# A change to a kernel

A Trainium2 kernel in Tile for eight cores. Each change is traced through the code before it is run; then its result is given, and at the end why.

## The inputs

From the reference program:

~~~python
kernel_name = 'mk_adj_ffn_d1_adj_r2_43191f'
~~~

The reference program's inputs, by name, type and shape, before any split over the cores:

~~~text
x: bfloat16 [2048, 256]
adj: bfloat16 [2048, 2048]
L0_gnn_W_neigh: bfloat16 [256, 256]
L0_gnn_b_neigh: bfloat16 [256]
L0_gnn_W_self: bfloat16 [256, 256]
L0_gnn_b_self: bfloat16 [256]
L0_ffn_Wg: bfloat16 [256, 8]
L0_ffn_bg: bfloat16 [8]
L0_ffn_W1: bfloat16 [8, 256, 1024]
L0_ffn_b1: bfloat16 [8, 1024]
L0_ffn_W2: bfloat16 [8, 1024, 256]
L0_ffn_b2: bfloat16 [8, 256]
~~~

## The kernel

This version passes the check below.

~~~python
import concourse.bass as bass
from concourse import mybir
BF = mybir.dt.bfloat16
F32 = mybir.dt.float32
ALU = mybir.AluOpType
ACT = mybir.ActivationFunctionType
ET = mybir.EngineType
ALL = [list(range(8))]
C0, C1 = 32, 64
H0, H1 = C0 // 16, C1 // 16
HH = H0 + H1
EPS = 1e-5
def input_shard_spec():
    rows = (("core_a", "core_b", "hbm"), None)
    e3 = (("core_a", "core_b", "hbm"), None, None)
    return {"x": rows, "adj": rows, "L0_ffn_W1": e3, "L0_ffn_W2": e3, "L0_ffn_b1": rows}
def kernel(tc, ins, outs):
    nc = tc.nc
    V, S, G, T, Y = nc.vector, nc.scalar, nc.gpsimd, nc.tensor, nc.sync
    with tc.sbuf_pool(name="sbuf", bufs=1) as pool, tc.psum_pool(name="psum", bufs=7) as pp, \
            tc.psum_pool(name="psd", bufs=1) as pd:
        def ps(shape, dt=F32):
            return pp.tile(shape, dt, name="ps", tag="ps")
        def sb(name, shape, dt):
            return pool.tile(shape, dt, name=name)
        hall = [sb(f"hall{t}", [128, 8, 256], BF) for t in range(2)]
        xr = [sb("xr0", [128, 8, 2, C0], BF), sb("xr1", [128, 8, 2, C1], BF)]
        yr = [sb("yr0", [128, H0, 256], BF), sb("yr1", [128, H1, 256], BF)]
        oall = [sb(f"oall{t}", [128, 8, 256], BF) for t in range(2)]
        with tc.collective(replica_groups=ALL, sems=8,
                           shared_outs=[a[:] for a in hall + xr + yr + oall]) as cc, \
                tc.manual_schedule(engines={ET.PE, ET.Activation, ET.DVE, ET.Pool, ET.SP}):
            sems = iter(cc.sems)
            def exchange(dst, src, dep, **kw):
                sem = next(sems)
                inc = cc.remote_dma_broadcast_einops(dst, src, remote_sem=sem, **kw)
                return cc.wait_inc(sem, inc, acquire=[dep])
            wn = sb("wn", [128, 2, 256], BF)
            Y.dma_start(out=wn[:], in_=ins["L0_gnn_W_neigh"].rearrange("(t p) d -> p t d", p=128))
            xs = sb("xs", [128, 2, 256], BF)
            Y.dma_start(out=xs[:], in_=ins["x"].rearrange("(t p) d -> p t d", p=128))
            adj = [sb(f"adj{q}", [128, 2, 512], BF) for q in range(4)]
            av = ins["adj"].rearrange("(t p) j -> p t j", p=128)
            for q in range(4):
                Y.dma_start(out=adj[q][:], in_=av[:, :, q * 512:(q + 1) * 512])
            ws = sb("ws", [128, 2, 256], BF)
            Y.dma_start(out=ws[:], in_=ins["L0_gnn_W_self"].rearrange("(t p) d -> p t d", p=128))
            wg = sb("wg", [128, 2, 8], BF)
            Y.dma_start(out=wg[:], in_=ins["L0_ffn_Wg"].rearrange("(t p) e -> p t e", p=128))
            gb = sb("gb", [2, 256], BF)
            Y.dma_start(out=gb[0:1, :], in_=ins["L0_gnn_b_neigh"][:].unsqueeze(0))
            Y.dma_start(out=gb[1:2, :], in_=ins["L0_gnn_b_self"][:].unsqueeze(0))
            bg = sb("bg", [1, 8], BF)
            Y.dma_start(out=bg[:], in_=ins["L0_ffn_bg"][:].unsqueeze(0))
            b2 = sb("b2", [8, 256], BF)
            Y.dma_start(out=b2[:], in_=ins["L0_ffn_b2"][:, :])
            b1s = sb("b1s", [8, 128], BF)
            Y.dma_start(out=b1s[:], in_=ins["L0_ffn_b1"].rearrange("o (t p) -> (o t) p", p=128))
            epst = sb("epst", [128, 1], F32)
            warm = sb("warm", [128, 512], BF)
            onesm = sb("onesm", [128, 128], BF)
            V.memset(warm[:], 0.0)
            V.memset(epst[:], EPS)
            V.memset(onesm[:], 1.0 / 256)
            dump = sb("dump", [128, 1], F32)
            S.activation(dump[:], epst[:], ACT.Sqrt)
            ident = sb("ident", [128, 128], BF)
            identf = sb("identf", [128, 128], F32)
            ones = sb("ones", [128, 128], BF)
            tri = sb("tri", [128, 128], BF)
            iot = sb("iot", [128, HH, 16], BF)
            G.memset(ones[:], 1.0)
            G.affine_select(out=ident[:], in_=ones[:], compare_op=ALU.is_equal, fill=0.0, base=0,
                            pattern=[[-1, 128]], channel_multiplier=1)
            G.affine_select(out=tri[:], in_=ones[:], compare_op=ALU.is_gt, fill=0.0, base=0,
                            pattern=[[1, 128]], channel_multiplier=-1)
            G.iota(iot[:], [[16, HH], [1, 16]], base=-256, channel_multiplier=0,
                   allow_small_or_imprecise_dtypes=True)
            G.tensor_copy(identf[:], ident[:])
            dps = pd.tile([128, 512], F32, name="dps")
            def busy(n, cols=256):
                for _ in range(n):
                    T.matmul(dps[:, 0:cols], warm[:, 0:128], warm[:, 0:cols], start=True, stop=True)
            busy(12, 128)
            def transposed(dst, src, eng):
                p = ps([128, 2, 256], BF)
                for a in range(2):
                    for b in range(2):
                        T.transpose(p[:, b, a * 128:(a + 1) * 128], src[:, a, b * 128:(b + 1) * 128], ident[:])
                eng(dst[:], p[:])
            def colsum(wT, name):
                p = ps([128, 256])
                for k in range(2):
                    T.matmul(p[:], ones[:], wT[:, k, :], start=k == 0, stop=k == 1)
                c = sb(name, [128, 256], F32)
                S.copy(c[:], p[:])
                return c
            wnT = sb("wnT", [128, 2, 256], BF)
            wsT = sb("wsT", [128, 2, 256], BF)
            xT = sb("xT", [128, 2, 256], BF)
            transposed(wnT, wn, S.copy)
            busy(2, 128)
            transposed(xT, xs, S.copy)
            busy(2, 128)
            sta = sb("sta", [128, 2, 6], F32)
            mva = sb("mva", [128, 2, 2], F32)
            for t in range(2):
                V.bn_stats(sta[:, t, :], xs[:, t, :])
            for t in range(2):
                V.bn_aggr(mva[:, t, :], sta[:, t, :])
            rsa = sb("rsa", [128, 2], F32)
            S.activation(rsa[:], mva[:, :, 1], ACT.Sqrt, bias=epst[:])
            V.reciprocal(rsa[:], rsa[:])
            csn = colsum(wnT, "csn")
            tmp2 = sb("tmp2", [128, 2, 256], F32)
            for t in range(2):
                V.tensor_scalar(tmp2[:, t, :], csn[:], mva[:, t, 0:1], rsa[:, t:t + 1], ALU.mult, ALU.mult)
            g = [sb(f"g{t}", [128, 256], BF) for t in range(2)]
            gp = []
            for t in range(2):
                p = ps([128, 256])
                for k in range(2):
                    T.matmul(p[:], xT[:, k, t * 128:(t + 1) * 128], wnT[:, k, :], start=k == 0, stop=k == 1)
                gp.append(p)
            for t in range(2):
                V.scalar_tensor_tensor(g[t][:], gp[t][:], rsa[:, t:t + 1], tmp2[:, t, :], ALU.mult, ALU.subtract)
                ag = exchange(hall[t][:], g[t][:], hall[t][:], repeat="R p f -> S p R f")
            adjT = [sb(f"adjT{q}", [128, 4, 256], BF) for q in range(4)]
            def adj_block(q, evac):
                p = ps([128, 4, 256], BF)
                for j in range(4):
                    for t in range(2):
                        T.transpose(p[:, j, t * 128:(t + 1) * 128], adj[q][:, t, j * 128:(j + 1) * 128], ident[:])
                evac(adjT[q][:], p[:])
            adj_block(0, V.tensor_copy)
            adj_block(1, S.copy)
            adj_block(2, V.tensor_copy)
            adj_block(3, V.tensor_copy)
            transposed(wsT, ws, S.copy)
            nmr = sb("nmr", [128, 2], F32)
            V.scalar_tensor_tensor(nmr[:], mva[:, :, 0], -1.0, rsa[:], ALU.mult, ALU.mult)
            op = [ps([128, 256]) for _ in range(2)]
            def nsum(i, half, r0=0, r1=8, first=False, last=False):
                for r in range(r0, r1):
                    b = 2 * r + half
                    T.matmul(op[i][:], adjT[b // 4][:, b % 4, i * 128:(i + 1) * 128], hall[half][:, r, :],
                             start=first and r == r0, stop=last and r == r1 - 1)
            css = colsum(wsT, "css")
            bip = ps([128, 256])
            T.matmul(bip[:], ones[0:2, :], gb[:], start=True, stop=True)
            hsv = sb("hsv", [128, 2, 256], F32)
            hs = sb("hs", [128, 2, 256], F32)
            for t in range(2):
                V.scalar_tensor_tensor(hsv[:, t, :], css[:], nmr[:, t:t + 1], bip[:], ALU.mult, ALU.add)
            gps = ps([128, 16])
            T.matmul(gps[:, 0:8], onesm[:], wg[:, 0, :], start=True, stop=False)
            T.matmul(gps[:, 0:8], onesm[:], wg[:, 1, :], start=False, stop=True)
            T.matmul(gps[:, 8:16], ones[0:1, :], bg[:], start=True, stop=True)
            wgc = sb("wgc", [128, 2, 8], F32)
            bgb = sb("bgb", [128, 8], F32)
            for t in range(2):
                V.tensor_tensor(wgc[:, t, :], wg[:, t, :], gps[:, 0:8], ALU.subtract)
            V.tensor_copy(bgb[:], gps[:, 8:16])
            b1p = ps([128, 8], BF)
            T.transpose(b1p[:], b1s[:], ident[0:8, 0:8])
            b1T = sb("b1T", [128, 8], F32)
            V.tensor_copy(b1T[:], b1p[:])
            nsum(0, 0, first=True)
            for t in range(2):
                p = ps([128, 256])
                for k in range(2):
                    T.matmul(p[:], xT[:, k, t * 128:(t + 1) * 128], wsT[:, k, :], start=k == 0, stop=k == 1)
                V.scalar_tensor_tensor(hs[:, t, :], p[:], rsa[:, t:t + 1], hsv[:, t, :], ALU.mult, ALU.add)
            dgp = ps([128, 2])
            for t in range(2):
                for b in range(16):
                    T.matmul(dgp[:, t:t + 1], adjT[b // 4][:, b % 4, t * 128:(t + 1) * 128], ones[:, 0:1],
                             start=b == 0, stop=b == 15)
            deg = sb("deg", [128, 2], F32)
            rdeg = sb("rdeg", [128, 2], F32)
            V.tensor_scalar(deg[:], dgp[:], EPS, None, ALU.add)
            V.reciprocal(rdeg[:], deg[:])
            nsum(0, 1, last=True)
            nsum(1, 0, first=True)
            w1 = sb("w1", [128, 2, 1024], BF)
            w2 = sb("w2", [128, 8, 256], BF)
            for d in (Y.dma_start(out=w1[:], in_=ins["L0_ffn_W1"].rearrange("o (k p) f -> p (o k) f", p=128)),
                      Y.dma_start(out=w2[:], in_=ins["L0_ffn_W2"].rearrange("o (k p) f -> p (o k) f", p=128))):
                tc.add_manual_dep(d.ins, ag.ins.name,
                                  mybir.DependencyInfo(mybir.DependencyClass.Sync, mybir.DependencyReason.DATA),
                                  reason="queue order")
            x1 = [sb(f"x1{t}", [128, 256], F32) for t in range(2)]
            t1 = [sb(f"t1{t}", [128, 256], F32) for t in range(2)]
            xn = [sb(f"xn{t}", [128, 256], BF) for t in range(2)]
            x1T = [sb(f"x1T{t}", [128, 2, 128], F32) for t in range(2)]
            stb = [sb(f"stb{t}", [128, 6], F32) for t in range(2)]
            mvb = [sb(f"mvb{t}", [128, 2], F32) for t in range(2)]
            rsb = [sb(f"rsb{t}", [128, 1], F32) for t in range(2)]
            lg = [sb(f"lg{t}", [128, 8], F32) for t in range(2)]
            m8 = [sb(f"m8{t}", [128, 8], F32) for t in range(2)]
            mk = [sb(f"mk{t}", [128, 8], BF) for t in range(2)]
            pm = [sb(f"pm{t}", [128, 8], F32) for t in range(2)]
            base = sb("base", [128, 8], F32)
            sd = [sb("sd0", [128, HH, 8, 16], BF), sb("sd1", [128, H1, 8, 16], BF)]
            sw = [sb("sw0", [128, HH, 8, 16], BF), sb("sw1", [128, H1, 8, 16], BF)]
            lp = [None, None]
            cp = [None, None]
            def x1_a(t):
                V.scalar_tensor_tensor(t1[t][:], op[t][:], rdeg[:, t:t + 1], hs[:, t, :], ALU.mult, ALU.add)
            def x1_b(t):
                V.scalar_tensor_tensor(x1[t][:], t1[t][:], 0.0, xs[:, t, :], ALU.max, ALU.add)
                p = ps([128, 2, 128])
                for k in range(2):
                    T.transpose(p[:, k, :], x1[t][:, k * 128:(k + 1) * 128], identf[:])
                S.copy(x1T[t][:], p[:])
            def x1_c(t):
                V.bn_stats(stb[t][:], x1[t][:])
                V.bn_aggr(mvb[t][:], stb[t][:])
                S.activation(rsb[t][:], mvb[t][:, 1:2], ACT.Sqrt, bias=epst[:])
            def logits(t):
                lp[t] = ps([128, 8])
                for k in range(2):
                    T.matmul(lp[t][:], x1T[t][:, k, :], wgc[:, k, :], start=k == 0, stop=k == 1)
            def route_a(t):
                V.reciprocal(rsb[t][:], rsb[t][:])
                G.tensor_scalar(xn[t][:], x1[t][:], mvb[t][:, 0:1], rsb[t][:], ALU.subtract, ALU.mult)
            def route_b(t):
                V.scalar_tensor_tensor(lg[t][:], lp[t][:], rsb[t][:], bgb[:], ALU.mult, ALU.add)
                V.max(m8[t][:], lg[t][:])
            def route_c(t):
                V.tensor_scalar(mk[t][:], lg[t][:], m8[t][:, 1:2], None, ALU.is_ge)
                cp[t] = ps([128, 16])
                T.matmul(cp[t][:, 0:8], tri[:], mk[t][:], start=True, stop=True)
                if t == 0:
                    T.matmul(cp[t][:, 8:16], ones[:], mk[t][:], start=True, stop=True)
            def route_d(t):
                V.scalar_tensor_tensor(pm[t][:], mk[t][:], -256.0, cp[t][:, 0:8], ALU.mult, ALU.add)
            def onehot(t, lo, hi):
                off = 0 if t == 0 else 0
                n = hi - lo
                V.tensor_tensor(sd[t][:, lo:hi],
                                iot[:, lo + off:hi + off, :].unsqueeze(2).to_broadcast([128, n, 8, 16]),
                                pm[t][:].unsqueeze(1).unsqueeze(3).to_broadcast([128, n, 8, 16]), ALU.is_equal)
            x1_a(0)
            x1_b(0)
            x1_c(0)
            nsum(1, 1, 0, 4)
            logits(0)
            route_a(0)
            route_b(0)
            route_c(0)
            nsum(1, 1, 4, 8, last=True)
            route_d(0)
            onehot(0, 0, H0)
            x1_a(1)
            x1_b(1)
            xd = [sb("xd0", [128, 8, 2, C0], BF), sb("xd1", [128, 8, 2, C1], BF)]
            def send(i):
                exchange(xr[i][:].rearrange("p r k c -> p r (k c)"), xd[i][:].rearrange("p e k c -> p e (k c)"),
                         xr[i][:], rearrange="R p S f -> S p R f")
            dp0 = [ps([128, 8, C0]) for _ in range(2)]
            for k in range(2):
                T.matmul(dp0[k][:], xn[0][:, k * 128:(k + 1) * 128],
                         sd[0][:, 0:H0].rearrange("p h e c -> p e h c"), start=True, stop=True)
                (S.copy if k else V.tensor_copy)(xd[0][:, :, k, :], dp0[k][:])
            send(0)
            x1_c(1)
            logits(1)
            route_a(1)
            route_b(1)
            route_c(1)
            V.tensor_scalar(base[:], cp[0][:, 8:16], float(C0), 0.0, ALU.subtract, ALU.max)
            route_d(1)
            V.tensor_tensor(pm[1][:], pm[1][:], base[:], ALU.add)
            onehot(1, 0, H1)
            onehot(0, H0, HH)
            busy(4, 128)
            swT = [sb("swT0", [128, HH, 128], BF), sb("swT1", [128, H1, 128], BF)]
            wT = sb("wT", [8, 2, 128], BF)
            y = [sb("y0", [128, H0, 256], BF), sb("y1", [128, H1, 256], BF)]
            hts = [sb("ht0", [128, 8, H0, 8, 16], BF), sb("ht1", [128, 8, H1, 8, 16], BF)]
            wb = [sb(f"wb{t}", [128, 8], BF) for t in range(2)]
            def up(i, f0=0, f1=8):
                hc = (H0, H1)[i]
                for f in range(f0, f1):
                    p = ps([128, 8, hc, 16])
                    for k in range(2):
                        T.matmul(p[:], w1[:, k, f * 128:(f + 1) * 128], xr[i][:, :, k, :], start=k == 0, stop=k == 1)
                    o = hts[i][:, f].rearrange("p h s c -> p s h c")
                    if f % 2 and (i or f > 3):
                        V.tensor_scalar(o, p[:], b1T[:, f:f + 1], 0.0, ALU.add, ALU.max)
                    else:
                        S.activation(o, p[:], ACT.Relu, bias=b1T[:, f:f + 1])
            def down(i):
                for j in range((H0, H1)[i]):
                    p = ps([128, 256])
                    for f in range(8):
                        T.matmul(p[:], hts[i][:, f, j].rearrange("p s c -> p (s c)"), w2[:, f, :],
                                 start=f == 0, stop=f == 7)
                    (S.copy if j % 2 else V.tensor_copy)(y[i][:, j, :], p[:])
            def back(i):
                exchange(yr[i][:], y[i][:], yr[i][:], rearrange="R (S c) h f -> S (R c) h f")
            def dispatch1():
                dp1 = [ps([128, 8, C1]) for _ in range(2)]
                for k in range(2):
                    T.matmul(dp1[k][:], xn[1][:, k * 128:(k + 1) * 128],
                             sd[1][:].rearrange("p h e c -> p e h c"), start=True, stop=False)
                    T.matmul(dp1[k][:], xn[0][:, k * 128:(k + 1) * 128],
                             sd[0][:, H0:HH].rearrange("p h e c -> p e h c"), start=False, stop=True)
                    (S.copy if k else V.tensor_copy)(xd[1][:, :, k, :], dp1[k][:])
                send(1)
            def combine_weights():
                nm = [sb(f"nm{t}", [128, 1], F32) for t in range(2)]
                ex = [sb(f"ex{t}", [128, 8], F32) for t in range(2)]
                em = [sb(f"em{t}", [128, 8], F32) for t in range(2)]
                sm = [sb(f"sm{t}", [128, 1], F32) for t in range(2)]
                for t in range(2):
                    V.tensor_scalar(nm[t][:], m8[t][:, 0:1], -1.0, None, ALU.mult)
                for t in range(2):
                    S.activation(ex[t][:], lg[t][:], ACT.Exp, bias=nm[t][:])
                for t in range(2):
                    V.scalar_tensor_tensor(em[t][:], ex[t][:], 1.0, mk[t][:], ALU.mult, ALU.mult, accum_out=sm[t][:])
                for t in range(2):
                    V.reciprocal(sm[t][:], sm[t][:])
                for t in range(2):
                    V.tensor_scalar(wb[t][:], em[t][:], sm[t][:], None, ALU.mult)
                for t in range(2):
                    n = HH if t == 0 else H1
                    G.tensor_tensor(sw[t][:], sd[t][:], wb[t][:].unsqueeze(1).unsqueeze(3).to_broadcast([128, n, 8, 16]),
                                    ALU.mult)
            def combine_mats():
                for t in range(2):
                    n = HH if t == 0 else H1
                    p = ps([128, n, 128], BF)
                    for i in range(n):
                        T.transpose(p[:, i, :], sw[t][:, i].rearrange("p e c -> p (e c)"), ident[:])
                    S.copy(swT[t][:], p[:])
                    p = ps([8, 128], BF)
                    T.transpose(p[:], wb[t][:], ident[:])
                    V.tensor_copy(wT[:, t, :], p[:])
            up(0, 0, 4)
            dispatch1()
            up(0, 4, 8)
            down(0)
            back(0)
            combine_weights()
            up(1)
            combine_mats()
            down(1)
            back(1)
            o = [sb(f"o{t}", [128, 256], BF) for t in range(2)]
            fp = [ps([128, 256]) for _ in range(2)]
            for t in range(2):
                T.matmul(fp[t][:], wT[:, t, :], b2[:], start=True, stop=False)
            for i in range(H0):
                T.matmul(fp[0][:], swT[0][:, i, :], yr[0][:, i, :], start=False, stop=False)
            busy(8)
            for t in range(2):
                for i in range(H1):
                    T.matmul(fp[t][:], swT[t][:, (H0 if t == 0 else 0) + i, :], yr[1][:, i, :],
                             start=False, stop=i == H1 - 1)
                V.tensor_tensor(o[t][:], fp[t][:], x1[t][:], ALU.add)
                exchange(oall[t][:], o[t][:], oall[t][:], repeat="R p f -> S p R f")
            ov = outs[0].rearrange("(r t p) d -> p r t d", r=8, p=128)
            for t in range(2):
                Y.dma_start(out=ov[:, :, t], in_=oall[t][:])
~~~

## The check

Each version is built for the chip and then run in the instruction-level simulator with its race detector on. The run must end, and the outputs must be finite and agree with the reference within bounds. A version can fail by a data race, a semaphore race, a deadlock, NaN or inf, wrong values, a read of memory that it has not written, or a refusal by the build. The simulator fills memory that was never written with NaN and refuses most reads of bytes that still belong to an earlier tile. Tile gives a tile its slot at its first write; tiles of one tag take their slots in the order in which the code first writes them, while other ready work may be reordered; a deadlock over slots is found when the kernel is built. The race detector takes semaphore waits and drains, with what follows from them, as order. Queue order serves between TensorE's matmuls and transposes, except in the row-tile case below; on another engine it does not order a compute instruction's write after an earlier compute instruction's read, whatever the distance. It also counts as data races, when nothing orders them, two engines on one PSUM bank and 32-partition quadrant, reads included; two matmuls from different row tiles of one tiling mode into one bank and quadrant; and two Pool instructions in which different Q7 cores both read or both write the same 16 partitions, the cores being counted from each operand's start partition. A wait on an engine's compute instruction covers its earlier compute instructions. Most reads of SBUF or PSUM bytes last written under another tensor's name are refused, padding included.

## Change 1, to the kernel above

~~~diff
--- before.py
+++ after.py
@@ -74,9 +74,14 @@
                             pattern=[[-1, 128]], channel_multiplier=1)
             G.affine_select(out=tri[:], in_=ones[:], compare_op=ALU.is_gt, fill=0.0, base=0,
                             pattern=[[1, 128]], channel_multiplier=-1)
+            G.affine_select(out=tri[:], in_=tri[:], compare_op=ALU.not_equal, fill=-256.0, base=0,
+                            pattern=[[1, 128]], channel_multiplier=-1)
             G.iota(iot[:], [[16, HH], [1, 16]], base=-256, channel_multiplier=0,
                    allow_small_or_imprecise_dtypes=True)
             G.tensor_copy(identf[:], ident[:])
+            tie = sb("tie", [128, 8], F32)
+            G.iota(tie[:], [[-1, 8]], base=0, channel_multiplier=0, allow_small_or_imprecise_dtypes=True)
+            G.tensor_scalar(tie[:], tie[:], 1e-6, None, ALU.mult)
             dps = pd.tile([128, 512], F32, name="dps")
             def busy(n, cols=256):
                 for _ in range(n):
@@ -100,8 +105,6 @@
             xT = sb("xT", [128, 2, 256], BF)
             transposed(wnT, wn, S.copy)
             busy(2, 128)
-            transposed(xT, xs, S.copy)
-            busy(2, 128)
             sta = sb("sta", [128, 2, 6], F32)
             mva = sb("mva", [128, 2, 2], F32)
             for t in range(2):
@@ -110,11 +113,10 @@
                 V.bn_aggr(mva[:, t, :], sta[:, t, :])
             rsa = sb("rsa", [128, 2], F32)
             S.activation(rsa[:], mva[:, :, 1], ACT.Sqrt, bias=epst[:])
+            transposed(xT, xs, V.tensor_copy)
             V.reciprocal(rsa[:], rsa[:])
             csn = colsum(wnT, "csn")
             tmp2 = sb("tmp2", [128, 2, 256], F32)
-            for t in range(2):
-                V.tensor_scalar(tmp2[:, t, :], csn[:], mva[:, t, 0:1], rsa[:, t:t + 1], ALU.mult, ALU.mult)
             g = [sb(f"g{t}", [128, 256], BF) for t in range(2)]
             gp = []
             for t in range(2):
@@ -123,20 +125,23 @@
                     T.matmul(p[:], xT[:, k, t * 128:(t + 1) * 128], wnT[:, k, :], start=k == 0, stop=k == 1)
                 gp.append(p)
             for t in range(2):
+                V.tensor_scalar(tmp2[:, t, :], csn[:], mva[:, t, 0:1], rsa[:, t:t + 1], ALU.mult, ALU.mult)
                 V.scalar_tensor_tensor(g[t][:], gp[t][:], rsa[:, t:t + 1], tmp2[:, t, :], ALU.mult, ALU.subtract)
                 ag = exchange(hall[t][:], g[t][:], hall[t][:], repeat="R p f -> S p R f")
             adjT = [sb(f"adjT{q}", [128, 4, 256], BF) for q in range(4)]
-            def adj_block(q, evac):
+            def adj_block(q, *evac):
                 p = ps([128, 4, 256], BF)
                 for j in range(4):
                     for t in range(2):
                         T.transpose(p[:, j, t * 128:(t + 1) * 128], adj[q][:, t, j * 128:(j + 1) * 128], ident[:])
-                evac(adjT[q][:], p[:])
-            adj_block(0, V.tensor_copy)
-            adj_block(1, S.copy)
+                n = 4 // len(evac)
+                for i, ev in enumerate(evac):
+                    ev(adjT[q][:, i * n:(i + 1) * n], p[:, i * n:(i + 1) * n])
+            adj_block(0, S.copy)
+            adj_block(1, V.tensor_copy)
             adj_block(2, V.tensor_copy)
-            adj_block(3, V.tensor_copy)
             transposed(wsT, ws, S.copy)
+            adj_block(3, S.copy, V.tensor_copy)
             nmr = sb("nmr", [128, 2], F32)
             V.scalar_tensor_tensor(nmr[:], mva[:, :, 0], -1.0, rsa[:], ALU.mult, ALU.mult)
             op = [ps([128, 256]) for _ in range(2)]
@@ -152,6 +157,23 @@
             hs = sb("hs", [128, 2, 256], F32)
             for t in range(2):
                 V.scalar_tensor_tensor(hsv[:, t, :], css[:], nmr[:, t:t + 1], bip[:], ALU.mult, ALU.add)
+            dgp = [ps([128, 1]) for _ in range(2)]
+            deg = sb("deg", [128, 2], F32)
+            rdeg = sb("rdeg", [128, 2], F32)
+            def self_mm(t):
+                p = ps([128, 256])
+                for k in range(2):
+                    T.matmul(p[:], xT[:, k, t * 128:(t + 1) * 128], wsT[:, k, :], start=k == 0, stop=k == 1)
+                V.scalar_tensor_tensor(hs[:, t, :], p[:], rsa[:, t:t + 1], hsv[:, t, :], ALU.mult, ALU.add)
+            def degree(t):
+                for b in range(16):
+                    T.matmul(dgp[t][:], adjT[b // 4][:, b % 4, t * 128:(t + 1) * 128], ones[:, 0:1],
+                             start=b == 0, stop=b == 15)
+                V.tensor_scalar(deg[:, t:t + 1], dgp[t][:], EPS, None, ALU.add)
+                V.reciprocal(rdeg[:, t:t + 1], deg[:, t:t + 1])
+            nsum(0, 0, first=True)
+            self_mm(0)
+            degree(0)
             gps = ps([128, 16])
             T.matmul(gps[:, 0:8], onesm[:], wg[:, 0, :], start=True, stop=False)
             T.matmul(gps[:, 0:8], onesm[:], wg[:, 1, :], start=False, stop=True)
@@ -160,28 +182,13 @@
             bgb = sb("bgb", [128, 8], F32)
             for t in range(2):
                 V.tensor_tensor(wgc[:, t, :], wg[:, t, :], gps[:, 0:8], ALU.subtract)
-            V.tensor_copy(bgb[:], gps[:, 8:16])
+            V.tensor_tensor(bgb[:], gps[:, 8:16], tie[:], ALU.add)
+            nsum(0, 1, last=True)
+            nsum(1, 0, first=True)
             b1p = ps([128, 8], BF)
             T.transpose(b1p[:], b1s[:], ident[0:8, 0:8])
             b1T = sb("b1T", [128, 8], F32)
-            V.tensor_copy(b1T[:], b1p[:])
-            nsum(0, 0, first=True)
-            for t in range(2):
-                p = ps([128, 256])
-                for k in range(2):
-                    T.matmul(p[:], xT[:, k, t * 128:(t + 1) * 128], wsT[:, k, :], start=k == 0, stop=k == 1)
-                V.scalar_tensor_tensor(hs[:, t, :], p[:], rsa[:, t:t + 1], hsv[:, t, :], ALU.mult, ALU.add)
-            dgp = ps([128, 2])
-            for t in range(2):
-                for b in range(16):
-                    T.matmul(dgp[:, t:t + 1], adjT[b // 4][:, b % 4, t * 128:(t + 1) * 128], ones[:, 0:1],
-                             start=b == 0, stop=b == 15)
-            deg = sb("deg", [128, 2], F32)
-            rdeg = sb("rdeg", [128, 2], F32)
-            V.tensor_scalar(deg[:], dgp[:], EPS, None, ALU.add)
-            V.reciprocal(rdeg[:], deg[:])
-            nsum(0, 1, last=True)
-            nsum(1, 0, first=True)
+            S.copy(b1T[:], b1p[:])
             w1 = sb("w1", [128, 2, 1024], BF)
             w2 = sb("w2", [128, 8, 256], BF)
             for d in (Y.dma_start(out=w1[:], in_=ins["L0_ffn_W1"].rearrange("o (k p) f -> p (o k) f", p=128)),
@@ -199,8 +206,7 @@
             lg = [sb(f"lg{t}", [128, 8], F32) for t in range(2)]
             m8 = [sb(f"m8{t}", [128, 8], F32) for t in range(2)]
             mk = [sb(f"mk{t}", [128, 8], BF) for t in range(2)]
-            pm = [sb(f"pm{t}", [128, 8], F32) for t in range(2)]
-            base = sb("base", [128, 8], F32)
+            base = sb("base", [128, 8], BF)
             sd = [sb("sd0", [128, HH, 8, 16], BF), sb("sd1", [128, H1, 8, 16], BF)]
             sw = [sb("sw0", [128, HH, 8, 16], BF), sb("sw1", [128, H1, 8, 16], BF)]
             lp = [None, None]
@@ -229,18 +235,19 @@
                 V.max(m8[t][:], lg[t][:])
             def route_c(t):
                 V.tensor_scalar(mk[t][:], lg[t][:], m8[t][:, 1:2], None, ALU.is_ge)
-                cp[t] = ps([128, 16])
-                T.matmul(cp[t][:, 0:8], tri[:], mk[t][:], start=True, stop=True)
+                cp[t] = ps([128, 8])
+                T.matmul(cp[t][:], tri[:], mk[t][:], start=True, stop=t == 0)
                 if t == 0:
-                    T.matmul(cp[t][:, 8:16], ones[:], mk[t][:], start=True, stop=True)
-            def route_d(t):
-                V.scalar_tensor_tensor(pm[t][:], mk[t][:], -256.0, cp[t][:, 0:8], ALU.mult, ALU.add)
+                    cnt = ps([128, 8])
+                    T.matmul(cnt[:], ones[:], mk[t][:], start=True, stop=True)
+                    cp.append(cnt)
+                else:
+                    T.matmul(cp[t][:], ones[0:1, :], base[0:1, :], start=False, stop=True)
             def onehot(t, lo, hi):
-                off = 0 if t == 0 else 0
                 n = hi - lo
                 V.tensor_tensor(sd[t][:, lo:hi],
-                                iot[:, lo + off:hi + off, :].unsqueeze(2).to_broadcast([128, n, 8, 16]),
-                                pm[t][:].unsqueeze(1).unsqueeze(3).to_broadcast([128, n, 8, 16]), ALU.is_equal)
+                                iot[:, lo:hi, :].unsqueeze(2).to_broadcast([128, n, 8, 16]),
+                                cp[t][:].unsqueeze(1).unsqueeze(3).to_broadcast([128, n, 8, 16]), ALU.is_equal)
             x1_a(0)
             x1_b(0)
             x1_c(0)
@@ -248,12 +255,11 @@
             logits(0)
             route_a(0)
             route_b(0)
+            nsum(1, 1, 4, 8, last=True)
             route_c(0)
-            nsum(1, 1, 4, 8, last=True)
-            route_d(0)
             onehot(0, 0, H0)
             x1_a(1)
-            x1_b(1)
+            busy(2, 128)
             xd = [sb("xd0", [128, 8, 2, C0], BF), sb("xd1", [128, 8, 2, C1], BF)]
             def send(i):
                 exchange(xr[i][:].rearrange("p r k c -> p r (k c)"), xd[i][:].rearrange("p e k c -> p e (k c)"),
@@ -264,14 +270,15 @@
                          sd[0][:, 0:H0].rearrange("p h e c -> p e h c"), start=True, stop=True)
                 (S.copy if k else V.tensor_copy)(xd[0][:, :, k, :], dp0[k][:])
             send(0)
+            V.tensor_scalar(base[:], cp[2][:], float(C0), 0.0, ALU.subtract, ALU.max)
+            x1_b(1)
             x1_c(1)
+            busy(4, 128)
             logits(1)
             route_a(1)
             route_b(1)
+            busy(6, 128)
             route_c(1)
-            V.tensor_scalar(base[:], cp[0][:, 8:16], float(C0), 0.0, ALU.subtract, ALU.max)
-            route_d(1)
-            V.tensor_tensor(pm[1][:], pm[1][:], base[:], ALU.add)
             onehot(1, 0, H1)
             onehot(0, H0, HH)
             busy(4, 128)
@@ -334,7 +341,7 @@
                     p = ps([128, n, 128], BF)
                     for i in range(n):
                         T.transpose(p[:, i, :], sw[t][:, i].rearrange("p e c -> p (e c)"), ident[:])
-                    S.copy(swT[t][:], p[:])
+                    (V.tensor_copy if t else S.copy)(swT[t][:], p[:])
                     p = ps([8, 128], BF)
                     T.transpose(p[:], wb[t][:], ident[:])
                     V.tensor_copy(wT[:, t, :], p[:])
@@ -345,16 +352,15 @@
             back(0)
             combine_weights()
             up(1)
-            combine_mats()
             down(1)
             back(1)
+            combine_mats()
             o = [sb(f"o{t}", [128, 256], BF) for t in range(2)]
             fp = [ps([128, 256]) for _ in range(2)]
             for t in range(2):
                 T.matmul(fp[t][:], wT[:, t, :], b2[:], start=True, stop=False)
             for i in range(H0):
                 T.matmul(fp[0][:], swT[0][:, i, :], yr[0][:, i, :], start=False, stop=False)
-            busy(8)
             for t in range(2):
                 for i in range(H1):
                     T.matmul(fp[t][:], swT[t][:, (H0 if t == 0 else 0) + i, :], yr[1][:, i, :],
~~~

### Trace

1. The hunks, in order.
- Constants: a second `affine_select` on `tri` with fill -256; new SBUF tile `tie` [128,8] F32.
- `xT` transposition moves after the Sqrt and is evacuated by DVE; one `busy` goes.
- `tmp2` is now computed inside the `g` loop.
- `adj_block` takes several evacuators; block 3 is split between ACT and DVE; blocks 0 and 1 swap engines.
- `dgp` becomes two [128,1] tiles; new functions `self_mm(t)` and `degree(t)`; the `nsum` calls move.
- `bgb` adds `tie`; the old loops for `hs` and `dgp` go; `b1T` is evacuated by ACT.
- `pm` goes; `base` becomes BF.
- `route_c` makes [128,8] `cp` tiles and a `cnt`; `route_d` goes; `onehot` reads `cp` in PSUM.
- `route_c(0)`, `x1_b(1)` and the `base` line move; `busy` calls are added.
- One `swT` evacuation moves to DVE; `combine_mats` moves after `back(1)`; `busy(8)` goes.

2. `tri`: does the second select keep the prefix sum? The first leaves 1 where column > partition and 0 elsewhere. The second keeps entries where column - partition is not 0 and puts -256 on the diagonal, a value exact in bf16. The matmul with `mk` then gives (earlier tokens) - 256*mk, which is what `route_d` formed in `pm`. An unselected token gives a value from 0 to 127, and `iot` covers -256 upwards for HH = 6 blocks, -256 to -161, so it cannot match. The arithmetic holds. Pool reads and rewrites the same partitions with the same cores, and Tile tracks the dependence.

3. `tie`: iota writes 0 to -7 under that name, then Pool scales it by 1e-6; only `bgb` reads it. `V.tensor_tensor(bgb[:], gps[:, 8:16], tie[:], ALU.add)` has one PSUM input, within the limit of one that the Trainium skill's PSUM page states. The offset of at most 7e-6 adjusts near-ties only.

4. `adj_block(3, S.copy, V.tensor_copy)`: n = 2, so ACT reads p[:, 0:2] and DVE p[:, 2:4]. A tile of 4*256*2 = 2048 bytes is one bank, and the PSUM page says that even two reads in one bank and quadrant collide. Are they ordered? Tile serializes two engines on one bank within a tensor, and a PSUM tile is one tensor, so this closes. The destination halves are disjoint.

5. `xT`, `csn`, `tmp2`: `xs` comes by DMA, `rsa` is written by Sqrt then reciprocal before its first use in the `g` loop, and `csn` is written by `colsum` before. No read precedes its writer.

6. The deleted lines wrote, for t = 0 and t = 1, `hs[:, t, :]`, and for both columns `deg` and `rdeg`. Who writes them now? `self_mm(t)` writes `hs[:, t, :]`; `degree(t)` writes `deg[:, t:t + 1]` and `rdeg[:, t:t + 1]`. The calls printed are
`nsum(0, 0, first=True)`, `self_mm(0)`, `degree(0)`.
After them come `gps`, `wgc`, `bgb`, `nsum(0, 1, last=True)`, `nsum(1, 0, first=True)`, `b1p`. Is there a call with argument 1 elsewhere?

7. The gaps between hunks test this. The hunk at new line 157 has 23 lines, to 179, and the next begins at 182; lines 180 and 181 are the unchanged bias matmul into `gps[:, 8:16]` and the `wgc` tile. That hunk runs to 194; the next begins at 206, and the lines between are the weight DMAs and the `x1` to `rsb` tiles. The hunk from 235 runs to 253, line 254 is the unchanged `nsum(1, 1, 0, 4)`, and the next starts at 255. No unchanged line can call a function that the change introduces, and the added lines call only `self_mm(0)` and `degree(0)`. So the bodies for t = 1 never run.

8. The read: `x1_a(1)` is still called after `onehot(0, 0, H0)`, and executes
`V.scalar_tensor_tensor(t1[t][:], op[t][:], rdeg[:, t:t + 1], hs[:, t, :], ALU.mult, ALU.add)` with t = 1. It reads `rdeg[:, 1:2]`, 4 bytes per partition, and `hs[:, 1, :]`, 1024 bytes per partition. `hs` has only `hs[:, 0, :]` written and `rdeg` only column 0. Each tile is a single allocation under its own name in a pool with bufs=1, so no other write covers those bytes. `dgp[1]` is likewise never written; having no first write it takes no slot, and nothing reads it. The read of unwritten SBUF is certain on every schedule. The fill there is NaN, so `t1[1]` would follow with NaN if the read were let through.

9. Slots of tag `ps`, 7: around the dispatch the live tiles are `cp[0]` (until `onehot(0, H0, HH)`), `cnt` (until `base`), two `dp0`, then the `x1_b(1)` transposes, `lp[1]` and `cp[1]`. `op[1]` is released by `x1_a(1)`, and `dp0` and `cnt` leave before `cp[1]` is needed. That is at most 7. No cycle is visible.

10. `route_c(1)`: `cp[1]` accumulates `tri`·`mk[1]` with start, then `ones[0:1, :]` by `base[0:1, :]` without start. `base` is written by DVE from `cp[2]` after `send(0)`, before `route_c(1)`. `cp = [None, None]` grows by `append(cnt)` on t = 0, so index 2 exists. Counts up to 96 are exact in bf16. `onehot` reads one PSUM operand and one in SBUF, which is legal.

11. Tail: `combine_mats` needs `sw` and `wb`, both from `combine_weights()`, which is still called earlier; `fp` follows and needs `wT` and `swT`, both written. Eight `exchange` calls remain for eight semaphores: two hall, two sends, two backs, two outputs.

12. The routing, PSUM sharing and semaphores close. What remains is the lost t = 1 half of `hs` and `rdeg`, read by `x1_a(1)`. It is met on every schedule, before the second dispatch. The forecast is a failure by a read of memory never written; NaN in the results is the other face of the same fault and ranks second as a label.

Verdict before the run: it reads memory that it has not written, or goes out of bounds (chance of passing: 3 in 100).

### Result

The version read memory that it had not written, or went out of bounds.

~~~text
concourse.bass_interp.WorkerFailure: Worker process crashed during simulation: 2 (exit code 1), 3 (exit code 1), 4 (exit code 1), 5 (exit code 1), 6 (exit code 1), 7 (exit code 1), 8 (exit code 1)
Worker 2 raised RuntimeError: Attempt to read data for sbuf tensor hs_289 (id: 53) accessed memory that's uninitialized
(The other workers' errors are in this exception's `raised`, and on stderr.)
~~~

## Trying a fix

Steps 6 to 8 found this fault: worker 2 stops at tensor hs_289 (id: 53), the `hs` whose half for t = 1 has no writer. A repair must call both `self_mm(1)` and `degree(1)` before `x1_a(1)`, since `rdeg` has the same gap.

~~~diff
--- before.py
+++ after.py
@@ -186,4 +186,6 @@
             nsum(0, 1, last=True)
             nsum(1, 0, first=True)
+            self_mm(1)
+            degree(1)
             b1p = ps([128, 8], BF)
             T.transpose(b1p[:], b1s[:], ident[0:8, 0:8])
~~~

The two calls write `hs[:, 1, :]`, `deg[:, 1:2]` and `rdeg[:, 1:2]` from tiles already filled, well before `x1_a(1)`. At that place `op[0]`, `op[1]`, the product tile of `self_mm(1)` and `dgp[1]` need four of seven slots, and DVE frees the last two at once. The open sum in `op[1]` has its own bank. The remaining risk is a second fault in the routing, such as the diagonal of -256 or the offset `tie`, which the crash hid; it looks small. Chance of passing: 88 in 100.

The patched version passed the check.

The pass confirms that `hs` and `rdeg` now have writers for t = 1 and that no hidden fault fails the check; the patched version was not run on a chip. The patch cures the fault and gives up no line of the change. No run tested another hunk alone. "A repair must call both" is too strong, as the same work could stand inline. By the code, right after `degree(0)` is another place for the calls; no run tried it.

## Why change 1 failed

The deciding rule, a refusal to read memory that was never written, comes from the check; that no line writes the slices comes from the code. Before the change two loops over `range(2)`, and one `deg` and `rdeg` pair over both columns, filled them ahead of `x1_a(1)`.

A chip would be harmed too: the instruction would use whatever SBUF held for the neighbour scale and the self term of the second 128 rows, so by the code those rows, and the routing that follows from them, would be wrong.

The trace in hindsight. The forecast was right, by the real cause. Steps 6 to 8 decided it and hold. The result settles that a read of `hs` was refused; the message does not show `rdeg`, which step 8 names beside it.

Step 10's "Counts up to 96 are exact in bf16" also holds: a count of at most 128 tokens less 32 gives at most 96. Step 9's slot argument was a sketch; the first run got through the build to the simulation, and the patched version passed, so no deadlock over slots is there.

To carry over. When a loop over t is turned into functions called with a fixed argument, list every index the old loop wrote and find a write for each, by a call or inline, before the first read of that slice.
